# State scan: extra identity matmuls on the tensor engine in the spare columns of the transpose banks

A Trainium2 kernel in raw Bass, reviewed for correctness before it was run.

## The reference

~~~python
import numpy as np
import jax
import jax.numpy as jnp
def _softmax(x, axis=-1):
    return jax.nn.softmax(x, axis=axis)
def _gelu(x):
    return jax.nn.gelu(x, approximate=True)
def _silu(x):
    return jax.nn.silu(x)
def _sigmoid(x):
    return jax.nn.sigmoid(x)
def _layernorm(x, axis=-1, eps=1e-05):
    m = jnp.mean(x, axis=axis, keepdims=True)
    v = jnp.var(x, axis=axis, keepdims=True)
    return (x - m) / jnp.sqrt(v + eps)
def _scatter_add(tgt, idx, src, axis=0):
    return tgt.at[idx].add(src)
def _segment_sum(src, seg, n):
    return jax.ops.segment_sum(src, seg, n)
kernel_name = 'mk_adaln_d2_jaxref_r4_d32104'
def setup_inputs(seed: int=0):
    np.random.seed(seed)
    _w = jnp.asarray
    def _L0_attn_setup():
        import math
        import jax, jax.numpy as jnp
        import numpy as np
        E = 256
        H = 16
        D = E // H
        def _l2norm(t, eps=1e-12):
            n = jnp.sqrt(jnp.sum(t * t, axis=-1, keepdims=True))
            return t / jnp.maximum(n, eps)
        key = jax.random.key(seed)
        ks = jax.random.split(key, 10)
        s = 0.02
        x = jax.random.normal(ks[0], (2, 1024, E), dtype=jnp.float32)
        Wq = jax.random.normal(ks[1], (E, E), dtype=jnp.float32) * s
        Wk = jax.random.normal(ks[2], (E, E), dtype=jnp.float32) * s
        Wv = jax.random.normal(ks[3], (E, E), dtype=jnp.float32) * s
        Walpha = jax.random.normal(ks[4], (E, H), dtype=jnp.float32) * s
        Wbeta = jax.random.normal(ks[5], (E, H), dtype=jnp.float32) * s
        A_log = jnp.linspace(0.0, math.log(16.0), H).astype(jnp.float32)
        dt_bias = jnp.zeros((H,), dtype=jnp.float32)
        Wgate = jax.random.normal(ks[6], (E, E), dtype=jnp.float32) * s
        Wout = jax.random.normal(ks[7], (E, E), dtype=jnp.float32) * s
        rms_w = jnp.ones((D,), dtype=jnp.float32)
        return {'x': x, 'Wq': Wq, 'Wk': Wk, 'Wv': Wv, 'Walpha': Walpha, 'Wbeta': Wbeta, 'A_log': A_log, 'dt_bias': dt_bias, 'Wgate': Wgate, 'Wout': Wout, 'rms_w': rms_w}
    _L0_attn_in = _L0_attn_setup()
    def _L0_ffn_setup():
        import jax, jax.numpy as jnp
        import numpy as np
        B, S, D, E, H, K = (64, 512, 256, 32, 1024, 8)
        key = jax.random.key(seed)
        k0, k1, k2, k3 = jax.random.split(key, 4)
        x = jax.random.normal(k0, (B, S, D), jnp.float32)
        gate_w = jax.random.normal(k1, (E, D), jnp.float32) * (1.0 / np.sqrt(D))
        gate_b = jnp.zeros((E,), jnp.float32)
        w1 = jax.random.normal(k2, (E, D + 1, H), jnp.float32) * (1.0 / np.sqrt(D + 1))
        w2 = jax.random.normal(k3, (E, H + 1, D), jnp.float32) * (1.0 / np.sqrt(H + 1))
        return {'x': x, 'gate_w': gate_w, 'gate_b': gate_b, 'w1': w1, 'w2': w2}
    _L0_ffn_in = _L0_ffn_setup()
    _L0_c = _w((lambda *s: np.random.randn(*s).astype(np.float32) * 0.05)(2, 256))
    _L0_wmod = _w((lambda *s: np.random.randn(*s).astype(np.float32) * 0.05)(256, 6 * 256) * 256 ** (-0.5))
    def _L1_attn_setup():
        import jax, jax.numpy as jnp
        import numpy as np
        B, S, D = (2, 1024, 256)
        LOOKBACK = 64
        TOPK = 16
        CHUNK = 32
        NEG = -1e+30
        def _phrase_states(h):
            b, seq, d = h.shape
            hc = h.reshape(b, seq // CHUNK, CHUNK, d)
            pref = jnp.cumsum(hc, axis=2)
            denom = jnp.arange(1, CHUNK + 1, dtype=h.dtype).reshape(1, 1, CHUNK, 1)
            return (pref / denom).reshape(b, seq, d)
        def _shift1(x):
            return jnp.pad(x, ((0, 0), (1, 0), (0, 0)))[:, :-1]
        key = jax.random.key(seed)
        ks = jax.random.split(key, 11)
        s = 0.02
        inp = {'h': jax.random.normal(ks[0], (B, S, D), jnp.float32)}
        names = ['q_w', 'k_w', 'v_w', 'pk_w', 'pv_w']
        for i, n in enumerate(names):
            inp[n] = jax.random.normal(ks[1 + i], (D, D), jnp.float32) * s
            inp[n.replace('_w', '_b')] = jax.random.normal(ks[6 + i], (D,), jnp.float32) * s
        return inp
    _L1_attn_in = _L1_attn_setup()
    def _L1_ffn_setup():
        import jax, jax.numpy as jnp
        import numpy as np
        B, S, D = (2, 512, 256)
        DFF = 512
        E_FFN = 8
        E_ZERO = 4
        E_TOT = E_FFN + E_ZERO
        TOP_K = 2
        key = jax.random.key(seed)
        k1, k2, k3, k4 = jax.random.split(key, 4)
        x = jax.random.normal(k1, (B, S, D), dtype=jnp.float32)
        gate_w = jax.random.normal(k2, (E_TOT, D), dtype=jnp.float32) * (1.0 / np.sqrt(D))
        expert_bias = jnp.zeros((E_TOT,), dtype=jnp.float32)
        w1 = jax.random.normal(k3, (E_FFN, DFF, D), dtype=jnp.float32) * (1.0 / np.sqrt(D))
        w2 = jax.random.normal(k4, (E_FFN, D, DFF), dtype=jnp.float32) * (1.0 / np.sqrt(DFF))
        return {'x': x, 'gate_w': gate_w, 'expert_bias': expert_bias, 'w1': w1, 'w2': w2}
    _L1_ffn_in = _L1_ffn_setup()
    _L1_c = _w((lambda *s: np.random.randn(*s).astype(np.float32) * 0.05)(2, 256))
    _L1_wmod = _w((lambda *s: np.random.randn(*s).astype(np.float32) * 0.05)(256, 6 * 256) * 256 ** (-0.5))
    _d = {'L0_attn_x': _L0_attn_in['x'], 'L0_attn_Wq': _L0_attn_in['Wq'], 'L0_attn_Wk': _L0_attn_in['Wk'], 'L0_attn_Wv': _L0_attn_in['Wv'], 'L0_attn_Walpha': _L0_attn_in['Walpha'], 'L0_attn_Wbeta': _L0_attn_in['Wbeta'], 'L0_attn_A_log': _L0_attn_in['A_log'], 'L0_attn_dt_bias': _L0_attn_in['dt_bias'], 'L0_attn_Wgate': _L0_attn_in['Wgate'], 'L0_attn_Wout': _L0_attn_in['Wout'], 'L0_attn_rms_w': _L0_attn_in['rms_w'], 'L0_ffn_gate_w': _L0_ffn_in['gate_w'], 'L0_ffn_gate_b': _L0_ffn_in['gate_b'], 'L0_ffn_w1': _L0_ffn_in['w1'], 'L0_ffn_w2': _L0_ffn_in['w2'], 'L0_c': _L0_c, 'L0_wmod': _L0_wmod, 'L1_attn_q_w': _L1_attn_in['q_w'], 'L1_attn_q_b': _L1_attn_in['q_b'], 'L1_attn_k_w': _L1_attn_in['k_w'], 'L1_attn_k_b': _L1_attn_in['k_b'], 'L1_attn_v_w': _L1_attn_in['v_w'], 'L1_attn_v_b': _L1_attn_in['v_b'], 'L1_attn_pk_w': _L1_attn_in['pk_w'], 'L1_attn_pk_b': _L1_attn_in['pk_b'], 'L1_attn_pv_w': _L1_attn_in['pv_w'], 'L1_attn_pv_b': _L1_attn_in['pv_b'], 'L1_ffn_gate_w': _L1_ffn_in['gate_w'], 'L1_ffn_expert_bias': _L1_ffn_in['expert_bias'], 'L1_ffn_w1': _L1_ffn_in['w1'], 'L1_ffn_w2': _L1_ffn_in['w2'], 'L1_c': _L1_c, 'L1_wmod': _L1_wmod}
    _x0 = _d['L0_attn_x']
    _d['L0_attn_x'] = jax.random.normal(jax.random.fold_in(jax.random.key(seed), 1), (2, 4096, 256), dtype=_x0.dtype)
    del _x0
    return _d
def reference(L0_attn_x, L0_attn_Wq, L0_attn_Wk, L0_attn_Wv, L0_attn_Walpha, L0_attn_Wbeta, L0_attn_A_log, L0_attn_dt_bias, L0_attn_Wgate, L0_attn_Wout, L0_attn_rms_w, L0_ffn_gate_w, L0_ffn_gate_b, L0_ffn_w1, L0_ffn_w2, L0_c, L0_wmod, L1_attn_q_w, L1_attn_q_b, L1_attn_k_w, L1_attn_k_b, L1_attn_v_w, L1_attn_v_b, L1_attn_pk_w, L1_attn_pk_b, L1_attn_pv_w, L1_attn_pv_b, L1_ffn_gate_w, L1_ffn_expert_bias, L1_ffn_w1, L1_ffn_w2, L1_c, L1_wmod):
    def _L0_attn_ref(x, Wq, Wk, Wv, Walpha, Wbeta, A_log, dt_bias, Wgate, Wout, rms_w):
        import math
        import jax, jax.numpy as jnp
        import numpy as np
        E = 256
        H = 16
        D = E // H
        def _l2norm(t, eps=1e-12):
            n = jnp.sqrt(jnp.sum(t * t, axis=-1, keepdims=True))
            return t / jnp.maximum(n, eps)
        b, s, _ = x.shape
        q = (x @ Wq).reshape(b, s, H, D)
        k = (x @ Wk).reshape(b, s, H, D)
        v = (x @ Wv).reshape(b, s, H, D)
        q = _l2norm(q) / math.sqrt(D)
        k = _l2norm(k)
        dt = jax.nn.softplus(x @ Walpha + dt_bias)
        alpha = jnp.exp(-jnp.exp(A_log) * dt)
        beta = jax.nn.sigmoid(x @ Wbeta)
        qT = jnp.moveaxis(q, 1, 0)
        kT = jnp.moveaxis(k, 1, 0)
        vT = jnp.moveaxis(v, 1, 0)
        aT = jnp.moveaxis(alpha, 1, 0)
        bT = jnp.moveaxis(beta, 1, 0)
        state0 = jnp.zeros((b, H, D, D), dtype=x.dtype)
        def step(state, inp):
            q_t, k_t, v_t, a_t, b_t = inp
            state = a_t[..., None, None] * state
            stored = jnp.einsum('bhij,bhj->bhi', state, k_t)
            delta = b_t[..., None] * (v_t - stored)
            state = state + jnp.einsum('bhi,bhj->bhij', delta, k_t)
            o_t = jnp.einsum('bhij,bhj->bhi', state, q_t)
            return (state, o_t)
        qs = jnp.swapaxes(qT, 1, 2).swapaxes(1, 1)
        _, outs = jax.lax.scan(step, state0, (qT, kT, vT, aT, bT))
        out = jnp.moveaxis(outs, 0, 1)
        var = jnp.mean(out * out, axis=-1, keepdims=True)
        out = out * jax.lax.rsqrt(var + 1e-06) * rms_w
        out = out.reshape(b, s, E)
        gate = jax.nn.silu(x @ Wgate)
        return out * gate @ Wout
    def _L0_ffn_ref(x, gate_w, gate_b, w1, w2):
        import jax, jax.numpy as jnp
        import numpy as np
        B, S, D, E, H, K = (64, 512, 256, 32, 1024, 8)
        b, s, d = x.shape
        logits = jnp.einsum('bsd,ed->bse', x, gate_w) + gate_b
        probs = jax.nn.softmax(logits, axis=-2)
        vals_t, idx_t = jax.lax.top_k(probs.transpose(0, 2, 1), K)
        vals = vals_t.transpose(0, 2, 1)
        idx = idx_t.transpose(0, 2, 1)
        flat_idx = idx.reshape(b, K * E)
        tok = jnp.take_along_axis(x, flat_idx[:, :, None], axis=1)
        tok = tok.reshape(b, K, E, d)
        merged = jnp.einsum('bked,bke->bed', tok, vals)
        ones = jnp.ones(merged.shape[:-1] + (1,), merged.dtype)
        h = jnp.einsum('bei,eih->beh', jnp.concatenate([merged, ones], -1), w1)
        h = jax.nn.gelu(h, approximate=False)
        o = jnp.einsum('bej,ejo->beo', jnp.concatenate([h, ones], -1), w2)
        out_tok = jnp.einsum('beo,bke->bkeo', o, vals).reshape(b, K * E, d)
        out = jnp.zeros_like(x).at[jnp.arange(b)[:, None], flat_idx].add(out_tok)
        return out
    def _L1_attn_ref(h, q_w, q_b, k_w, k_b, v_w, v_b, pk_w, pk_b, pv_w, pv_b):
        import jax, jax.numpy as jnp
        import numpy as np
        B, S, D = (2, 1024, 256)
        LOOKBACK = 64
        TOPK = 16
        CHUNK = 32
        NEG = -1e+30
        def _phrase_states(h):
            b, seq, d = h.shape
            hc = h.reshape(b, seq // CHUNK, CHUNK, d)
            pref = jnp.cumsum(hc, axis=2)
            denom = jnp.arange(1, CHUNK + 1, dtype=h.dtype).reshape(1, 1, CHUNK, 1)
            return (pref / denom).reshape(b, seq, d)
        def _shift1(x):
            return jnp.pad(x, ((0, 0), (1, 0), (0, 0)))[:, :-1]
        b, seq, d = h.shape
        scale = 1.0 / np.sqrt(d)
        q = h @ q_w.T + q_b
        k = h @ k_w.T + k_b
        v = h @ v_w.T + v_b
        ph = _phrase_states(h)
        pk = ph @ pk_w.T + pk_b
        pv = ph @ pv_w.T + pv_b
        k_prev, v_prev = (_shift1(k), _shift1(v))
        pk_prev, pv_prev = (_shift1(pk), _shift1(pv))
        seq_score = jnp.einsum('bsd,bsd->bs', q, k_prev) * scale
        phr_score = jnp.einsum('bsd,bsd->bs', q, pk_prev) * scale
        k_pad = jnp.pad(k, ((0, 0), (LOOKBACK, 0), (0, 0)))
        t_idx = jnp.arange(seq)
        def step(_, l):
            kl = jax.lax.dynamic_slice_in_dim(k_pad, l, seq, axis=1)
            sc = jnp.einsum('bsd,bsd->bs', q, kl) * scale
            valid = t_idx + l >= LOOKBACK
            return (None, jnp.where(valid[None, :], sc, NEG))
        _, scores = jax.lax.scan(step, None, jnp.arange(LOOKBACK))
        scores = jnp.moveaxis(scores, 0, -1)
        top_sc, top_l = jax.lax.top_k(scores, TOPK)
        gidx = jnp.clip(t_idx[None, :, None] - LOOKBACK + top_l, 0, seq - 1)
        sem_v = jax.vmap(lambda vb, ib: vb[ib])(v, gidx)
        all_sc = jnp.concatenate([seq_score[..., None], top_sc, phr_score[..., None]], axis=-1)
        all_v = jnp.concatenate([v_prev[:, :, None, :], sem_v, pv_prev[:, :, None, :]], axis=2)
        w = jax.nn.softmax(all_sc, axis=-1)
        out = jnp.einsum('bsn,bsnd->bsd', w, all_v)
        return jnp.where(t_idx[None, :, None] > 0, out, jnp.zeros((), out.dtype))
    def _L1_ffn_ref(x, gate_w, expert_bias, w1, w2):
        import jax, jax.numpy as jnp
        import numpy as np
        B, S, D = (2, 512, 256)
        DFF = 512
        E_FFN = 8
        E_ZERO = 4
        E_TOT = E_FFN + E_ZERO
        TOP_K = 2
        logits = jnp.einsum('btd,ed->bte', x, gate_w) + expert_bias
        topk_logits, topk_idx = jax.lax.top_k(logits, TOP_K)
        topk_w = jax.nn.softmax(topk_logits, axis=-1)
        onehot = jax.nn.one_hot(topk_idx, E_TOT, dtype=x.dtype)
        w = jnp.einsum('btk,btke->bte', topk_w, onehot)
        w_ffn = w[..., :E_FFN]
        w_zero = jnp.sum(w[..., E_FFN:], axis=-1)
        h = jax.nn.silu(jnp.einsum('btd,efd->btef', x, w1))
        y = jnp.einsum('btef,edf->bted', h, w2)
        out = jnp.einsum('bte,bted->btd', w_ffn, y) + w_zero[..., None] * x
        return out
    x = L0_attn_x
    mod = (_silu(L0_c) @ L0_wmod).reshape(L0_c.shape[0], 6, 1, -1)
    sa, ca, ga, sb, cb, gb = (mod[:, 0], mod[:, 1], mod[:, 2], mod[:, 3], mod[:, 4], mod[:, 5])
    ga = (2 * (ga >= 0) - 1) * jnp.maximum(jnp.abs(ga), 0.25)
    gb = (2 * (gb >= 0) - 1) * jnp.maximum(jnp.abs(gb), 0.25)
    h = _layernorm(x, axis=-1) * (1 + ca) + sa
    x = x + ga * _L0_attn_ref(h, L0_attn_Wq, L0_attn_Wk, L0_attn_Wv, L0_attn_Walpha, L0_attn_Wbeta, L0_attn_A_log, L0_attn_dt_bias, L0_attn_Wgate, L0_attn_Wout, L0_attn_rms_w)
    h = _layernorm(x, axis=-1) * (1 + cb) + sb
    x = x + gb * _L0_ffn_ref(h, L0_ffn_gate_w, L0_ffn_gate_b, L0_ffn_w1, L0_ffn_w2)
    mod = (_silu(L1_c) @ L1_wmod).reshape(L1_c.shape[0], 6, 1, -1)
    sa, ca, ga, sb, cb, gb = (mod[:, 0], mod[:, 1], mod[:, 2], mod[:, 3], mod[:, 4], mod[:, 5])
    ga = (2 * (ga >= 0) - 1) * jnp.maximum(jnp.abs(ga), 0.25)
    gb = (2 * (gb >= 0) - 1) * jnp.maximum(jnp.abs(gb), 0.25)
    h = _layernorm(x, axis=-1) * (1 + ca) + sa
    x = x + ga * _L1_attn_ref(h, L1_attn_q_w, L1_attn_q_b, L1_attn_k_w, L1_attn_k_b, L1_attn_v_w, L1_attn_v_b, L1_attn_pk_w, L1_attn_pk_b, L1_attn_pv_w, L1_attn_pv_b)
    h = _layernorm(x, axis=-1) * (1 + cb) + sb
    x = x + gb * _L1_ffn_ref(h, L1_ffn_gate_w, L1_ffn_expert_bias, L1_ffn_w1, L1_ffn_w2)
    return x
_drawn_inputs = setup_inputs
def setup_inputs(seed=0):
    import zlib
    import numpy as np
    out = dict(_drawn_inputs(seed))
    spreads = {'L0_attn_dt_bias': (0.0, 2.0),
     'L0_attn_rms_w': (1.0, 0.6),
     'L0_ffn_gate_b': (0.0, 2.0),
     'L1_ffn_expert_bias': (0.0, 0.1)}
    factors = {'L0_attn_Wq': 3.264,
     'L0_attn_Wk': 3.261,
     'L0_attn_Wv': 3.229,
     'L0_attn_Walpha': 8.0,
     'L0_attn_Wbeta': 8.0,
     'L0_attn_A_log': 7.64,
     'L0_attn_Wgate': 3.28,
     'L0_attn_Wout': 3.217,
     'L0_ffn_gate_w': 7.767,
     'L0_ffn_w1': 6.168,
     'L0_ffn_w2': 5.5,
     'L0_c': 2.708,
     'L0_wmod': 2.803,
     'L1_attn_q_w': 2.742,
     'L1_attn_q_b': 47.215,
     'L1_attn_k_w': 2.76,
     'L1_attn_k_b': 64.0,
     'L1_attn_v_b': 6.784,
     'L1_attn_pk_w': 8.0,
     'L1_attn_pk_b': 64.0,
     'L1_attn_pv_w': 8.0,
     'L1_attn_pv_b': 64.0}
    for name, (base, spread) in spreads.items():
        noise = np.random.default_rng([zlib.crc32(name.encode()), seed]).standard_normal(out[name].shape)
        drawn = base * np.exp(spread * noise) if base else spread * noise
        out[name] = jnp.asarray(drawn.astype(out[name].dtype))
    for name, factor in factors.items():
        out[name] = (out[name] * factor).astype(out[name].dtype)
    return out
~~~

## The kernel before

This version passed the check below.

Parts that the change does not touch are left out, as marked.

~~~python
import concourse.bass as bass
from concourse import mybir
from concourse.alu_op_type import AluOpType as ALU
from contextlib import ExitStack
F32 = mybir.dt.float32
ACT = mybir.ActivationFunctionType
AX = mybir.AxisListType
AP = bass.AP
BATCH, SEQ, DIM = 2, 4096, 256
TOKENS = BATCH * SEQ
P = 128
HALVES = DIM // P
HEADS, HEAD = 16, 16
CHUNK = 16
GROUPS = TOKENS // (P * CHUNK)
GROUPS_PER_BATCH = GROUPS // BATCH
CHUNKS = TOKENS // CHUNK
MODS = 6 * DIM
MOD_SA, MOD_CA, MOD_GA, MOD_SB, MOD_CB, MOD_GB = range(6)
START = 1
def at(signals):
    return signals + START
class Semaphores:
# ... lines 24 to 26 left out
    def __call__(self, name):
        self.all.append(self.nc.alloc_semaphore(self.prefix + name))
        return self.all[-1]
    def from_zero(self, name):
        self.unstarted.append(self.nc.alloc_semaphore(self.prefix + name))
# ... lines 32 to 62 left out
def build_modulation(nc, d):
    with ExitStack() as ctx:
        sb = lambda name, shape: ctx.enter_context(nc.sbuf_tensor(name, shape, F32))
# ... lines 66 to 71 left out
        out_ps = ctx.enter_context(nc.psum_tensor("mod_ps", [BATCH, 2, 4 * 512], F32))
# ... lines 73 to 157 left out
PROJ = 4 * DIM + 2 * HEADS
AB = 2 * HEADS
TILE_CHUNKS = P // CHUNK
TILES_OF_GROUP = CHUNK
TILES = TOKENS // P
PAIRS = CHUNK * CHUNK * HEADS
UNITS, WIDTH = 4, 64
QUAD = P // UNITS
# ... lines 166 to 171 left out
def build_delta_chunks(nc, d, gamma_last):
    T = CHUNK
    LN = 4
    LAST_A = TILES + 3
    B_AT, C_LAG = TILES_OF_GROUP + 4, TILES_OF_GROUP + 20
    GAMMA_AT = 6
    ITERATIONS = TILES + C_LAG + 1
    PAIR_ROW = 2 * PAIRS // T
    V, K, Q = 0, DIM, 2 * DIM
    with ExitStack() as ctx:
        sb = lambda name, shape: ctx.enter_context(nc.sbuf_tensor("dc_" + name, shape, F32))
        ps = lambda name, shape: ctx.enter_context(nc.psum_tensor("dc_" + name, shape, F32))
# ... lines 184 to 242 left out
        CONSTS = 16 * (5 + 4 * BATCH)
# ... lines 244 to 247 left out
        with nc.Block() as block:
            @block.sync
            def _(sync):
# ... lines 251 to 279 left out
                sync.dma_start(weights[:, :, :], d["w_proj"].rearrange("(k p) n -> p k n", p=P)).then_inc(consts, 16)
                sync.dma_start(ident[:, :], d["ident"]).then_inc(consts, 16)
                sync.dma_start(dt_bias[:, :], d["dt_bias"].partition_broadcast(P)).then_inc(consts, 16)
                sync.dma_start(rate[:, 0, :], d["A_log"].partition_broadcast(P)).then_inc(consts, 16)
# ... lines 284 to 337 left out
            def _(pe):
                pe.wait_ge(consts, at(CONSTS))
                def turn(n):
# ... lines 341 to 346 left out
                    for k in range(HALVES):
                        mm = pe.transpose(t1_ps[:, k * P:(k + 1) * P], x[n // LN % 2][:, n % LN, k * P:(k + 1) * P], ident[:, :])
                    mm.then_inc(turned, 1)
                def project(n, to, columns, done):
                    for k in range(HALVES):
                        mm = pe.matmul(to, hT[n % 2][:, k, :], weights[:, k, columns], start=(k == 0), stop=(k == HALVES - 1), skip_group_check=True)
                    mm.then_inc(done, 1)
                def project_vk(n):
# ... lines 355 to 365 left out
                def turn_rows(n):
# ... lines 367 to 369 left out
                    for a, at_column in enumerate((Q, K)):
                        for k in range(HALVES):
                            mm = pe.transpose(t2_ps[:, (a * HALVES + k) * P:(a * HALVES + k + 1) * P], rows[n % 3][:, at_column + k * P:at_column + (k + 1) * P], ident[:, :])
                    mm.then_inc(t2_done, 1)
                def multiply_pairs(n):
# ... lines 375 to 377 left out
                    for half in range(HALVES):
                        for par in range(2):
                            for r in range(4):
                                for j in range(4):
                                    lines, tokens = slice(32 * r, 32 * r + 32), slice(32 * j, 32 * j + 32)
                                    to = pair_ps[tokens, r, :].rearrange("p (a n h q t) -> p a n h q t", a=2, n=2, h=HALVES, q=2)[:, :, n % 2, half, par, :]
                                    mm = pe.matmul(to, kz[n % 2][lines, par, half, tokens], qkT[n % 2][lines, :, half, tokens], start=True, stop=True, skip_group_check=True)
                    mm.then_inc(paired, 1)
                def turn_last(g, solves):
# ... lines 387 to 389 left out
                    for k in range(HALVES):
                        mm = pe.transpose(solve_ps[:, k * P:(k + 1) * P], last[:, k * 8:(k + 1) * 8, :].rearrange("p h j -> p (h j)"), ident[:, :])
                    mm.then_inc(last_turned, 1)
                def solve(c, copies):
# ... lines 394 to 398 left out
                    for h in range(HEADS):
                        for j in range(4):
                            tokens = slice(32 * j, 32 * j + 32)
                            mm = pe.matmul(solve_ps[tokens, :].rearrange("p (a f) -> p a f", a=2)[:, :, h * HEAD:(h + 1) * HEAD],
                                           blocks[c % 2][tokens, h, :, :].rearrange("p c t -> p (c t)"), sides[c % 2][tokens, :, h * HEAD:(h + 1) * HEAD],
                                           start=True, stop=True, skip_group_check=True)
                    mm.then_inc(tile_solved, 1)
                turn(0)
# ... lines 407 to 529 left out
            def _(vec):
# ... lines 531 to 657 left out
                def eliminate(g, r):
# ... lines 659 to 666 left out
                    if r == T - 2:
                        seq_b.tell(ins, solved, g + 1)
                    else:
                        seq_b.done(ins)
                def weigh_queries(g, step):
                    if step == 0:
                        seq_b.wait()
                        seq_b.done(vec.tensor_tensor(qkd[:, :], qkd[:, :], decay[:, :], ALU.mult))
                    else:
                        seq_b.wait()
                        seq_b.tell(vec.tensor_tensor(rows_of_pairs(qkd), rows_of_pairs(qkd), over_rows(1), ALU.mult), qkd_ready, g + 1)
# ... lines 678 to 713 left out
BATCH_TILES = SEQ // P
def build_state_scan(nc, d, gamma_last):
    N = TILE_CHUNKS
    with ExitStack() as ctx:
        sb = lambda name, shape: ctx.enter_context(nc.sbuf_tensor("ss_" + name, shape, F32))
        ps = lambda name, shape: ctx.enter_context(nc.psum_tensor("ss_" + name, shape, F32))
        sem = Semaphores(nc, ctx, "ss_")
        both = range(2)
        ident = sb("ident", [P, P])
        block_mask = sb("block_mask", [P, WIDTH])
        wq_rows = [sb(f"wq_rows{i}", [P, BATCH, 2, DIM]) for i in both]
# ... lines 725 to 729 left out
        state = [sb(f"state{b}", [P, HALVES, WIDTH]) for b in range(BATCH)]
        turn_ps = [ps(f"turn_ps{i}", [P, HALVES, 2 * P]) for i in both]
        read_ps = [ps(f"read_ps{b}", [P, 512]) for b in range(BATCH)]
        write_ps = [ps(f"write_ps{b}", [P, HALVES, 512]) for b in range(BATCH)]
# ... lines 734 to 736 left out
        out_done = [sem(f"out_done{i}") for i in both]
        turned, wq_low, wq_high, gammas_ready = map(sem, ("turned", "wq_low", "wq_high", "gammas_ready"))
        state_read = [sem(f"state_read{b}") for b in range(BATCH)]
        u_ready = [sem(f"u_ready{b}") for b in range(BATCH)]
# ... lines 741 to 746 left out
        PAIR = BATCH_TILES // 2
        WQ_LOADS = 2 * BATCH * 16
        LOADS = 2 * UNITS * BATCH * 16
        STORES = BATCH * 16
        uqs_v = d["uqs"].rearrange("u a t c f -> (u a t) c f")
        SETS = BATCH * 2
        TURN_AT, COPY_AT, TAKE_AT = 1, 2, 7
# ... lines 754 to 758 left out
        with nc.Block() as block:
            @block.sync
            def _(sync):
                sync.dma_start(ident[:, :], d["ident"]).then_inc(consts, 16)
                sync.dma_start(block_mask[:, :], d["block_mask"]).then_inc(consts, 16)
                sync.wait_ge(cleared, at(4))
                def load_wq(tile, i):
                    for b in range(BATCH):
                        sync.dma_start(wq_rows[i][:, b, 0, :], vw_v[b, bass.ds(tile, 1), :, DIM:2 * DIM].rearrange("a p f -> (a p) f")).then_inc(wq_in[i], 16)
                        sync.dma_start(wq_rows[i][:, b, 1, :], vw_v[b, bass.ds(tile, 1), :, 3 * DIM:4 * DIM].rearrange("a p f -> (a p) f")).then_inc(wq_in[i], 16)
                def load(tile, i):
                    for b in range(BATCH):
                        for u in range(UNITS):
                            sync.dma_start(k_rows[i][rows_of(u), b, :, :],
                                           vw_c[b, bass.ds(tile, 1), :, :, 2 * DIM + unit_column(u):2 * DIM + unit_column(u) + WIDTH].rearrange("a t c f -> (a t) c f")).then_inc(rows_in[i], 16)
                            sync.dma_start(u_rows[i][rows_of(u), b, :, :],
                                           vw_c[b, bass.ds(tile, 1), :, :, unit_column(u):unit_column(u) + WIDTH].rearrange("a t c f -> (a t) c f")).then_inc(rows_in[i], 16)
                def store(tile, i):
                    for b in range(BATCH):
                        sync.dma_start(uqs_v[:, bass.ds(tile * N + b * (CHUNKS // BATCH), N), :], solved[i][:, b, :, :]).then_inc(out_done[i], 16)
                def tile_pair(ii, left):
                    for i in both:
                        tile = ii * 2 + i
                        for b in range(BATCH):
                            sync.wait_ge(state_written[b], at((tile + 1) * N))
                        if left > 3 + i:
                            load_wq(tile + 3, 1 - i)
                        if left > 2 + i:
                            load(tile + 2, i)
                        store(tile, i)
                for i in both:
                    load_wq(i, i)
                    load(i, i)
                sync.wait_ge(turned, at(SETS))
                load_wq(2, 0)
                with sync.Fori(0, PAIR - 2) as ii:
                    tile_pair(ii, 6)
                tile_pair(PAIR - 2, 4)
                tile_pair(PAIR - 1, 2)
                for i in both:
                    sync.wait_ge(out_done[i], at(PAIR * STORES))
            @block.tensor
            def _(pe):
                pe.wait_ge(consts, at(32))
                def turn(tile, i, pair, n, k):
                    if n == 0 and k == 0:
                        pe.wait_ge(wq_in[i], at((pair + 1) * WQ_LOADS))
                    if n >= 2 and k == 0:
                        pe.wait_ge(wq_low, at(tile * SETS + n - 1))
                        pe.wait_ge(wq_high, at(tile * SETS + n - 1))
                    mm = pe.transpose(turn_ps[n % 2][:, k, 0:P], wq_rows[i][:, n // 2, n % 2, k * P:(k + 1) * P], ident[:, :])
                    if k == HALVES - 1:
                        mm.then_inc(turned, 1)
                def tile_pair(ii, more):
                    for i in both:
                        tile = ii * 2 + i
                        pe.wait_ge(wq_low, at((tile + 1) * SETS))
                        pe.wait_ge(wq_high, at((tile + 1) * SETS))
                        for c in range(N):
                            turning = TURN_AT <= c < TURN_AT + SETS and (more or i == 0)
                            for b in range(BATCH):
                                pe.wait_ge(state_ready[b], at(tile * N + c + 1))
                                for u in range(UNITS):
                                    k = u % HALVES
                                    mm = pe.matmul(read_ps[b][u * QUAD:(u + 1) * QUAD, 0:WIDTH], wq[i][:, b, u, c, :], state[b][:, k, :], start=True, stop=True, skip_group_check=True)
                                mm.then_inc(state_read[b], 1)
                            if turning:
                                turn(tile + 1, 1 - i, ii + i, c - TURN_AT, 0)
                            for b in range(BATCH):
                                pe.wait_ge(decay_ready[b], at(tile * N + c + 1))
                                pe.wait_ge(u_ready[b], at(tile * N + c + 1))
                                for u in range(UNITS):
                                    k = u % HALVES
                                    mm = pe.matmul(write_ps[b][side_of(u), k, 0:WIDTH], k_rows[i][rows_of(u), b, c, :], solved[i][rows_of(u), b, c, :], start=False, stop=True, skip_group_check=True)
                                mm.then_inc(state_written[b], 1)
                            if turning:
                                turn(tile + 1, 1 - i, ii + i, c - TURN_AT, 1)
                for b in range(BATCH):
                    pe.wait_ge(state_ready[b], at(1))
                    for k in range(HALVES):
                        mm = pe.matmul(write_ps[b][:, k, 0:WIDTH], ident[:, :], state[b][:, k, :], start=True, stop=True, skip_group_check=True)
                mm.then_inc(primed, 1)
                for n in range(SETS):
                    for k in range(HALVES):
                        turn(0, 0, 0, n, k)
                with pe.Fori(0, PAIR - 1) as ii:
                    tile_pair(ii, more=True)
                tile_pair(PAIR - 1, more=False)
            @block.scalar
            def _(act):
                def copy_turned(tile, i, n):
                    act.wait_ge(turned, at(tile * SETS + n + 1))
                    act.copy(wq[i][side_of(0), n // 2, 0:HALVES, :, n % 2 * CHUNK:(n % 2 + 1) * CHUNK],
                             turn_ps[n % 2][side_of(0), :, 0:P].rearrange("p k (c t) -> p k c t", c=N)).then_inc(wq_low, 1)
                def tile_pair(ii, more):
                    for i in both:
                        tile = ii * 2 + i
                        act.wait_ge(gammas_ready, at((tile + 1) * BATCH))
                        for c in range(N):
                            for b in range(BATCH):
                                act.wait_ge(state_ready[b], at(tile * N + c + 1))
                                for k in range(HALVES):
                                    ins = act.activation(write_ps[b][:, k, 0:WIDTH], state[b][:, k, :], ACT.Copy, scale=gammas[i][:, b, k, c:c + 1])
                                ins.then_inc(decay_ready[b], 1)
                            if COPY_AT <= c < COPY_AT + SETS and (more or i == 0):
                                copy_turned(tile + 1, 1 - i, c - COPY_AT)
                act.wait_ge(cleared, at(4))
                for n in range(SETS):
                    copy_turned(0, 0, n)
                act.wait_ge(primed, at(1))
                with act.Fori(0, PAIR - 1) as ii:
                    tile_pair(ii, more=True)
                tile_pair(PAIR - 1, more=False)
            @block.vector
            def _(vec):
                for i in both:
                    vec.memset(u_rows[i][:, :, :, :], 0.0).then_inc(cleared, 1)
                    vec.memset(wq[i][:, :, :, :, :], 0.0).then_inc(cleared, 1)
                for b in range(BATCH):
                    vec.memset(state[b][:, :, :], 0.0).then_inc(state_ready[b], 1)
                vec.wait_ge(consts, at(32))
                def take_gammas(tile, i, used):
                    for b in range(BATCH):
                        vec.wait_ge(decay_ready[b], at(used * N))
                        vec.tensor_copy(gammas[i][:, b, :, :], gamma_last[:, :, bass.ds(tile * N + b * (CHUNKS // BATCH), N)]).then_inc(gammas_ready, 1)
                def copy_turned(tile, i, n):
                    vec.wait_ge(turned, at(tile * SETS + n + 1))
                    vec.tensor_copy(wq[i][side_of(HALVES), n // 2, HALVES:UNITS, :, n % 2 * CHUNK:(n % 2 + 1) * CHUNK],
                                    turn_ps[n % 2][side_of(HALVES), :, 0:P].rearrange("p k (c t) -> p k c t", c=N)).then_inc(wq_high, 1)
                def tile_pair(ii, more):
                    for i in both:
                        tile = ii * 2 + i
                        vec.wait_ge(rows_in[i], at((ii + 1) * LOADS))
                        vec.wait_ge(out_done[i], at(ii * STORES))
                        for c in range(N):
                            for b in range(BATCH):
                                vec.wait_ge(state_read[b], at(tile * N + c + 1))
                                vec.tensor_tensor(solved[i][:, b, c, :], u_rows[i][:, b, c, :], read_ps[b][:, 0:WIDTH], ALU.subtract).then_inc(u_ready[b], 1)
                            if c == TAKE_AT and (more or i == 0):
                                take_gammas(tile + 1, 1 - i, tile)
                            for b in range(BATCH):
                                vec.wait_ge(state_written[b], at(tile * N + c + 1))
                                vec.tensor_tensor(state[b][:, :, :], write_ps[b][:, :, 0:WIDTH],
                                                  block_mask[:, :].unsqueeze(1).broadcast_to([P, HALVES, WIDTH]), ALU.mult).then_inc(state_ready[b], 1)
                            if COPY_AT <= c < COPY_AT + SETS and (more or i == 0):
                                copy_turned(tile + 1, 1 - i, c - COPY_AT)
                take_gammas(0, 0, 0)
                for n in range(SETS):
                    copy_turned(0, 0, n)
                with vec.Fori(0, PAIR - 1) as ii:
                    tile_pair(ii, more=True)
                tile_pair(PAIR - 1, more=False)
BATCH_TILES = SEQ // P
def flat(tile):
    return tile.rearrange("p t f -> p (t f)")
def build_delta_outputs(nc, d):
    T = CHUNK
    LATE = T // 2
    VEC_STEPS = 13
    FIRST_LOADS = 16 * (1 + 2 * UNITS)
    with ExitStack() as ctx:
        sb = lambda name, shape: ctx.enter_context(nc.sbuf_tensor("do_" + name, shape, F32))
        ps = lambda name, shape: ctx.enter_context(nc.psum_tensor("do_" + name, shape, F32))
        sem = Semaphores(nc, ctx, "do_")
        ident = sb("ident", [P, P])
        w_out = sb("w_out", [P, HALVES, DIM])
        rms_w = sb("rms_w", [P, HEAD])
# ... lines 926 to 945 left out
        with nc.Block() as block:
            @block.sync
            def _(sync):
                sync.dma_start(ident[:, :], d["ident"]).then_inc(consts, 16)
                sync.dma_start(w_out[:, :, :], d["w_out"].rearrange("(k p) n -> p k n", p=P)).then_inc(consts, 16)
                sync.dma_start(rms_w[:, :], d["rms_w"].partition_broadcast(P)).then_inc(consts, 16)
# ... lines 952 to 972 left out
            def _(act):
                with act.Fori(0, GROUPS // 2) as r:
                    for parity in both:
# ... lines 976 to 980 left out
                        for j in range(T):
                            act.wait_ge(turned, at(g * T + j + 1))
                            act.wait_ge(projected, at(g * T + j - 1 if j >= 2 else g * T))
                            act.copy(flat(oT[j % 2][:, :, :]), tr_ps[j % 2][:, 0:2 * P]).then_inc(oT_ready, 1)
            @block.gpsimd
# ... lines 986 to 994 left out
            def _(pe):
                pe.wait_ge(consts, at(48))
                with pe.Fori(0, GROUPS // 2) as r:
                    for parity in both:
                        g = r * 2 + parity
                        for lag in range(T):
                            pe.wait_ge(product_ready, at(g * T + lag + 1))
                            for t in range(T - LATE, T, 2):
                                if t + 1 < lag:
                                    continue
                                skip = 1 if t < lag else 0
                                to = (t - (T - LATE) + skip) * DIM
                                mm = pe.matmul(late_ps[:, to:to + (2 - skip) * DIM], ident[:, :], scratch[lag % 2][:, (t + skip - lag) * DIM:(t + 2 - lag) * DIM],
                                               start=(lag == 0), stop=(lag == t + 1), skip_group_check=True)
                            mm.then_inc(summed, 1)
                        pe.wait_ge(o_ready, at(g + 1))
                        for j in range(T + 1):
                            if j < T:
                                pe.wait_ge(oT_ready, at(g * T + j - 1 if j >= 2 else g * T))
                                for k in range(HALVES):
                                    mm = pe.transpose(tr_ps[j % 2][:, k * P:(k + 1) * P], o[parity][:, j, k * P:(k + 1) * P], ident[:, :])
                                mm.then_inc(turned, 1)
                            if j > 0:
                                i = j - 1
                                pe.wait_ge(oT_ready, at(g * T + i + 1))
                                pe.wait_ge(y_used, at(g * T + i - 1 if i >= 2 else g * T))
                                for k in range(HALVES):
                                    mm = pe.matmul(y_ps[i % 2][:, 0:DIM], oT[i % 2][:, k, :], w_out[:, k, :], start=(k == 0), stop=(k == HALVES - 1))
                                mm.then_inc(projected, 1)
            @block.vector
            def _(vec):
                vec.wait_ge(consts, at(48))
                with vec.Fori(0, GROUPS // 2) as r:
                    for parity in both:
# ... lines 1029 to 1034 left out
                        for lag in range(T):
                            n = T - lag
                            m = view(qkd[parity][:, :], [DIM + 1, n], [T, HEADS], [0, HEAD], offset=lag)
                            seq.wait()
                            vec.wait_ge(summed, at(g * T + lag - 1 if lag >= 2 else g * T))
                            seq.tell(vec.tensor_tensor(heads4(sc[lag % 2][:, 0:n, :]), heads4(u[parity][:, 0:n, :]), m, ALU.mult), product_ready, g * T + lag + 1)
                            if lag < T - LATE:
# ... lines 1042 to 1067 left out
EXPERTS, TOP, HIDDEN = 32, 8, 1024
HC = HIDDEN // P
def build_token_choice(nc, d, merged, chosen):
    T = CHUNK
    Q = 4
    QUADS = T // Q
    ALL_QUADS = GROUPS * QUADS
    WAYS = P // EXPERTS
    with ExitStack() as ctx:
        sb = lambda name, shape: ctx.enter_context(nc.sbuf_tensor("tc_" + name, shape, F32))
        ps = lambda name, shape: ctx.enter_context(nc.psum_tensor("tc_" + name, shape, F32))
        sem = Semaphores(nc, ctx, "tc_")
        both = range(2)
        ident = sb("ident", [P, P])
        stack = sb("stack", [P, EXPERTS])
        gate_w = sb("gate_w", [P, HALVES, EXPERTS])
# ... lines 1084 to 1111 left out
        CONSTS = 16 * (4 + BATCH + 4 * BATCH)
        sem.start()
        with nc.Block() as block:
            @block.sync
            def _(sync):
# ... lines 1117 to 1120 left out
                load_x(0)
                sync.dma_start(ident[:, :], d["ident"]).then_inc(consts, 16)
                sync.dma_start(stack[:, :], d["stack"]).then_inc(consts, 16)
                sync.dma_start(gate_w[:, :, :], d["gate0_wT"].rearrange("(k p) n -> p k n", p=P)).then_inc(consts, 16)
# ... lines 1125 to 1134 left out
            def _(pe):
                pe.wait_ge(consts, at(CONSTS))
                for b in range(BATCH):
                    for k in range(HALVES):
                        mm = pe.matmul(mg_ps[0:EXPERTS, 0, 0, b:b + 1], gate_w[:, k, :], mod_T[:, b, 0, k:k + 1], start=(k == 0), stop=(k == HALVES - 1), skip_group_check=True)
                mm.then_inc(shifted, 1)
                def turn(q, half):
# ... lines 1142 to 1145 left out
                    for k in range(HALVES):
                        for t in range(2):
                            mm = pe.transpose(tr_ps[n % 2][:, (k * 2 + t) * P:(k * 2 + t + 1) * P], h[:, q // QUADS, q % QUADS * Q + half * 2 + t, k * P:(k + 1) * P], ident[:, :])
                    mm.then_inc(turned, 1)
                def route(q):
# ... lines 1151 to 1164 left out
                for b in range(BATCH):
                    pe.wait_ge(chosen_ready, at(b + 1))
                    for gg in range(GROUPS_PER_BATCH):
# ... lines 1168 to 1170 left out
                        for j in range(T):
                            mm = pe.transpose(ch_ps[n % 2][:, j * EXPERTS:(j + 1) * EXPERTS],
                                              chosen[:, b, gg * P * T + j:(gg + 1) * P * T:T], ident[0:EXPERTS, 0:EXPERTS])
                        mm.then_inc(chosen_turned, 1)
                    tiles = GROUPS_PER_BATCH * T
# ... lines 1176 to 1178 left out
                    for n in range(tiles):
                        way = n % WAYS
                        mm = pe.matmul(part_ps[way * EXPERTS:(way + 1) * EXPERTS, 0:DIM], chosen_T[:, n, :], h[:, b * GROUPS_PER_BATCH + n // T, n % T, :],
                                       start=(n < WAYS), stop=(n >= tiles - WAYS), skip_group_check=True)
                    mm.then_inc(part_done, 1)
                    pe.wait_ge(part_ready, at(b + 1))
# ... lines 1185 to 1187 left out
                    for k in range(HALVES):
                        pe.matmul(mg_ps[:, 0, k, :], part[:, k * P:(k + 1) * P], stack[:, :], start=True, stop=True, skip_group_check=True)
                        mm = pe.matmul(mg_ps[:, 1, k, :], shift[:, b, k * P:(k + 1) * P], weight_of[:, b, :], start=True, stop=True, skip_group_check=True)
                    mm.then_inc(summed, 1)
            @block.scalar
# ... lines 1193 to 1232 left out
            def _(vec):
# ... lines 1234 to 1253 left out
                def peak(b):
                    vec.wait_ge(logits_out, at((b + 1) * ALL_QUADS // BATCH))
                    vec.tensor_reduce(stat[:, b, 0:1], probs[:, b, :], AX.X, ALU.max, negate=True).then_inc(peak_ready, 1)
                def choose(b):
                    vec.wait_ge(exp_done, at(b + 1))
# ... lines 1259 to 1268 left out
                    seq.wait()
                    seq.done(vec.tensor_scalar(weight_of[:, b, :], ident[0:EXPERTS, 0:EXPERTS], stat[:, b, 3:4], None, ALU.mult))
                def merge(b):
                    vec.wait_ge(part_done, at(b + 1))
# ... lines 1273 to 1292 left out
def build_experts(nc, d, merged, expert_out):
    SET = 4
    ROUNDS = EXPERTS // SET
    QUAD_ROWS = P // SET
    MEMBERS = SET * BATCH
    with ExitStack() as ctx:
        sb = lambda name, shape: ctx.enter_context(nc.sbuf_tensor("ex_" + name, shape, F32))
        ps = lambda name, shape: ctx.enter_context(nc.psum_tensor("ex_" + name, shape, F32))
# ... lines 1301 to 1322 left out
        with nc.Block() as block:
# ... lines 1324 to 1349 left out
            def _(pe):
                pe.wait_ge(consts, at(48))
                pe.wait_ge(picked_ready, at(2))
                for r in range(ROUNDS):
# ... lines 1354 to 1357 left out
                    for n in range(HIDDEN // 512):
                        for k in range(HALVES):
                            for j in range(SET):
                                mm = pe.matmul(rows_ps[s][quad(j), n * 512:(n + 1) * 512], picked[:, k, r * SET + j, :], w1[s][j][:, k, n * 512:(n + 1) * 512],
                                               start=(k == 0), stop=(k == HALVES - 1), skip_group_check=True)
                    mm.then_inc(up_done, 1)
                    pe.wait_ge(rows_ready, at(r + 1))
# ... lines 1365 to 1409 left out
def build_scatter(nc, d, chosen, expert_out):
    T = CHUNK
    with ExitStack() as ctx:
        sb = lambda name, shape: ctx.enter_context(nc.sbuf_tensor("sc_" + name, shape, F32))
        ps = lambda name, shape: ctx.enter_context(nc.psum_tensor("sc_" + name, shape, F32))
# ... lines 1415 to 1424 left out
        PAIRS_OF_TILES = T // 2
        ROUNDS = GROUPS // 2
        sem.start()
        with nc.Block() as block:
# ... lines 1429 to 1451 left out
            def _(pe):
                with pe.Fori(0, ROUNDS) as r:
                    for i in range(2):
                        g = r * 2 + i
                        pe.wait_ge(copied, at((g + 1) * 2))
                        for jj in range(PAIRS_OF_TILES):
                            n = g * PAIRS_OF_TILES + jj
                            pe.wait_ge(y_used, at(n - 1 if jj >= 2 else g * PAIRS_OF_TILES))
                            for s in range(2):
                                j = jj * 2 + s
# ... lines 1462 to 1475 left out
WINDOW, TOPK, PHRASE = 64, 16, 32
SPAN = WINDOW + P
NT = 4
STEP = NT * P
STEPS = SEQ // STEP
ALL_STEPS = BATCH * STEPS
NEG = -1e30
TAKEN = -3e38
FFN_EXPERTS, ALL_EXPERTS, DFF = 8, 12, 512
FC = DFF // P
PICKS = 2
SLOT_TILES = PICKS * TILES + FFN_EXPERTS
SLOTS = SLOT_TILES * P
ZERO_TILES = 4
NO_SLOT = float(1 << 20)
INT = mybir.dt.uint32
# ... lines 1492 to 1505 left out
def build_window_attention(nc, d, logits):
    NORM_STEPS, CARRY_STEPS = 16, 1
    MOMENT_STEPS, SCALE_STEPS = 10, 6
    VEC_STEPS = 54 + MOMENT_STEPS + SCALE_STEPS
    WIDE = 8
    with ExitStack() as ctx:
        sb = lambda name, shape, dt=F32: ctx.enter_context(nc.sbuf_tensor("wa_" + name, shape, dt))
        ps = lambda name, shape: ctx.enter_context(nc.psum_tensor("wa_" + name, shape, F32))
# ... lines 1514 to 1554 left out
        PH, MAX, WPH, SUM, INV = range(5)
# ... lines 1556 to 1568 left out
        CONSTS = 16 * 15
        CLEARED = 8
# ... lines 1571 to 1573 left out
        with nc.Block() as block:
# ... lines 1575 to 1617 left out
            def _(pe):
# ... lines 1619 to 1629 left out
                def wide(it, i, n):
                    pe.wait_ge(wide_out, at(it * WIDE + n - 1 if n >= 2 else it * WIDE))
                    bank = wide_ps[n % 2]
                    if n < HALVES:
# ... lines 1634 to 1643 left out
                def values(it, j):
                    pe.wait_ge(v_used, at(it * NT + j - 1 if j >= 2 else it * NT))
                    for which, src in ((0, hT), (1, phT)):
                        for k in range(HALVES):
# ... lines 1648 to 1650 left out
                def score(it, i, j):
                    pe.wait_ge(sc_used, at(it * NT + j - 1 if j >= 2 else it * NT))
                    for k in range(HALVES):
                        pe.matmul(sc_ps[j % 2][:, 0:SPAN], qT[i][:, k, j * P:(j + 1) * P], kT[i][:, k, j * P:j * P + SPAN], start=(k == 0), stop=(k == HALVES - 1))
# ... lines 1655 to 1807 left out
            def _(vec):
# ... lines 1809 to 1843 left out
                def step(it, n, r, front, norm):
# ... lines 1845 to 1868 left out
                    def weigh(j):
                        i = j % 2
                        vec.wait_ge(near_done, at(it * NT + j + 1))
                        vec.wait_ge(probs_turned, at(it * NT + j - 1 if j >= 2 else it * NT))
                        seq.tell(vec.scalar_tensor_tensor(probs[i][:, 2 * P - SPAN:], exps[j][:, 0, :], 1.0, exps[j][:, 1, :], ALU.mult, ALU.subtract,
                                                            accum_out=one[j][:, SUM:SUM + 1]), probs_ready, it * NT + j + 1)
# ... lines 1875 to 1930 left out
def build_slots(nc, d, route):
    E = FFN_EXPERTS
    logits, shares, pass_w, slots, tile_expert = (route[n] for n in ("logits", "shares", "pass_w", "slots", "tile_expert"))
    with ExitStack() as ctx:
        sb = lambda name, shape, dt=F32: ctx.enter_context(nc.sbuf_tensor("sl_" + name, shape, dt))
        ps = lambda name, shape: ctx.enter_context(nc.psum_tensor("sl_" + name, shape, F32))
# ... lines 1937 to 1965 left out
        with nc.Block() as block:
# ... lines 1967 to 1978 left out
            def _(pe):
                pe.wait_ge(consts, at(80))
                pe.wait_ge(either_ready, at(1))
                pe.matmul(rank_ps[:, :, :], before[:, :], either[:, :, :], start=True, stop=True)
                pe.matmul(total_ps[:, :, :], ones[:, :], either[:, :, :], start=True, stop=True).then_inc(counted, 1)
            @block.vector
            def _(vec):
# ... lines 1986 to 2068 left out
def build_dispatch(nc, d, route):
    slots = route["slots"]
    with ExitStack() as ctx:
        sb = lambda name, shape, dt=F32: ctx.enter_context(nc.sbuf_tensor("dp_" + name, shape, dt))
# ... lines 2073 to 2080 left out
        ROUNDS = ALL_STEPS // 2
# ... lines 2082 to 2117 left out
def build_slot_experts(nc, d, route):
    tile_expert = route["tile_expert"]
    AHEAD = 2
    with ExitStack() as ctx:
        sb = lambda name, shape, dt=F32: ctx.enter_context(nc.sbuf_tensor("se_" + name, shape, dt))
        ps = lambda name, shape: ctx.enter_context(nc.psum_tensor("se_" + name, shape, F32))
# ... lines 2124 to 2140 left out
        ROUNDS = SLOT_TILES // (2 * AHEAD)
# ... lines 2142 to 2145 left out
        with nc.Block() as block:
            @block.sync
            def _(sync):
                sync.dma_start(ident[:, :], d["ident"]).then_inc(consts, 16)
                for i in range(2 * AHEAD):
                    sync.dma_start(xs[i][:, :], slot_rows(d["xs"], i)).then_inc(xs_in[i], 16)
                def round_of(r, more):
                    for i in range(2 * AHEAD):
                        tile = r * (2 * AHEAD) + i
# ... lines 2155 to 2253 left out
def build_combine(nc, d, route):
    slots, shares, pass_w = route["slots"], route["shares"], route["pass_w"]
    VEC_STEPS, PREPARE_STEPS = 30, 2
    with ExitStack() as ctx:
        sb = lambda name, shape, dt=F32: ctx.enter_context(nc.sbuf_tensor("cb_" + name, shape, dt))
# ... lines 2259 to 2271 left out
        ROUNDS = ALL_STEPS // 2
# ... lines 2273 to 2337 left out
def build_mixture(nc, d, logits):
    with ExitStack() as ctx:
        sb = lambda name, shape, dt=F32: ctx.enter_context(nc.sbuf_tensor("mx_" + name, shape, dt))
# ... lines 2341 to 2349 left out
def build_program(nc, d):
    build_modulation(nc, d)
    with nc.sbuf_tensor("gamma_last", [P, HALVES, CHUNKS], F32) as gamma_last:
# ... lines 2353 to 2355 left out
    with ExitStack() as ffn:
        chosen = ffn.enter_context(nc.sbuf_tensor("chosen", [EXPERTS, BATCH, SEQ], F32))
        merged = ffn.enter_context(nc.sbuf_tensor("merged", [P, HALVES, EXPERTS, BATCH], F32))
        expert_out = ffn.enter_context(nc.sbuf_tensor("expert_out", [EXPERTS, BATCH, DIM], F32))
# ... lines 2360 to 2362 left out
    with nc.sbuf_tensor("logits", [P, TILES, ALL_EXPERTS], F32) as logits:
        build_window_attention(nc, d, logits)
        build_mixture(nc, d, logits)
def constants():
# ... lines 2367 to 2375 left out
    tables = {
        "ident": np.eye(P),
        "block_mask": np.tile(np.kron(np.eye(WIDTH // HEAD), np.ones((HEAD, HEAD))), (P // WIDTH, 1)),
        "ident_pair": np.tile(np.eye(WIDTH), (P // WIDTH, 1)),
# ... lines 2380 to 2388 left out
        "tile_starts": np.tile(P * np.arange(TILES), (P, 1)),
        "slot_tiles": np.tile(np.arange(SLOT_TILES), (P, 1)),
        "members": (np.arange(P)[:, None] // 32 == np.arange(8)[None] // BATCH) & (np.arange(P)[:, None] % 32 == np.arange(8)[None] % BATCH),
        "stack": np.tile(np.eye(EXPERTS), (P // EXPERTS, 1)),
        "numbers": np.tile(np.arange(ALL_EXPERTS), (P, 1)),
    }
    return {name: np.ascontiguousarray(table, dtype=np.float32) for name, table in tables.items()}
def kernel(**inputs):
# ... lines 2397 to 2421 left out
    for name, value in layouts.items():
        value = np.ascontiguousarray(value)
        arrays[f"in_{name}"] = value
        d[name] = nc.dram_tensor(f"in_{name}", value.shape, F32, kind="ExternalInput").ap()
# ... lines 2426 to 2431 left out
    for name, shape in scratch.items():
        d[name] = nc.dram_tensor(f"scratch_{name}", shape, F32, kind="Internal").ap()
    d["out"] = nc.dram_tensor("out", (TOKENS, DIM), F32, kind="ExternalOutput").ap()
# ... lines 2435 to 2438 left out
~~~

## The change

The recurrence in `build_state_scan` leaves the tensor engine idle while the scalar and vector engines produce the next state, so its clock can drop. The change issues two identity-by-identity matmuls per chunk step to keep the array active, and nothing reads their result. They write the unused columns `P:2 * P` of `turn_ps`. `fill` picks the bank being turned at that step and otherwise bank 0, and an added wait on `wq_low` and `wq_high` protects bank 0 once the turning steps are over.

~~~diff
--- before.py
+++ after.py
@@ -808,8 +808,11 @@
                         pe.wait_ge(wq_high, at(tile * SETS + n - 1))
                     mm = pe.transpose(turn_ps[n % 2][:, k, 0:P], wq_rows[i][:, n // 2, n % 2, k * P:(k + 1) * P], ident[:, :])
                     if k == HALVES - 1:
                         mm.then_inc(turned, 1)
+                def fill(c):
+                    bank = (c - TURN_AT) % 2 if TURN_AT <= c < TURN_AT + SETS else 0
+                    pe.matmul(turn_ps[bank][:, 0, P:2 * P], ident[:, :], ident[:, :], start=True, stop=True, skip_group_check=True)
                 def tile_pair(ii, more):
                     for i in both:
                         tile = ii * 2 + i
                         pe.wait_ge(wq_low, at((tile + 1) * SETS))
@@ -823,8 +826,12 @@
                                     mm = pe.matmul(read_ps[b][u * QUAD:(u + 1) * QUAD, 0:WIDTH], wq[i][:, b, u, c, :], state[b][:, k, :], start=True, stop=True, skip_group_check=True)
                                 mm.then_inc(state_read[b], 1)
                             if turning:
                                 turn(tile + 1, 1 - i, ii + i, c - TURN_AT, 0)
+                            if c == TURN_AT + SETS and (more or i == 0):
+                                pe.wait_ge(wq_low, at((tile + 1) * SETS + SETS - 1))
+                                pe.wait_ge(wq_high, at((tile + 1) * SETS + SETS - 1))
+                            fill(c)
                             for b in range(BATCH):
                                 pe.wait_ge(decay_ready[b], at(tile * N + c + 1))
                                 pe.wait_ge(u_ready[b], at(tile * N + c + 1))
                                 for u in range(UNITS):
@@ -832,8 +839,9 @@
                                     mm = pe.matmul(write_ps[b][side_of(u), k, 0:WIDTH], k_rows[i][rows_of(u), b, c, :], solved[i][rows_of(u), b, c, :], start=False, stop=True, skip_group_check=True)
                                 mm.then_inc(state_written[b], 1)
                             if turning:
                                 turn(tile + 1, 1 - i, ii + i, c - TURN_AT, 1)
+                            fill(c)
                 for b in range(BATCH):
                     pe.wait_ge(state_ready[b], at(1))
                     for k in range(HALVES):
                         mm = pe.matmul(write_ps[b][:, k, 0:WIDTH], ident[:, :], state[b][:, k, :], start=True, stop=True, skip_group_check=True)
~~~

## The check

The check is the build for the chip, then a run in the instruction-level simulator with its race detector on. The run must end, and the outputs must be finite and agree with the reference within bounds. The ways it can end:

A. it passes
B. a data race: two accesses to the same memory (SBUF, PSUM or DRAM) that nothing orders, a PSUM bank conflict among them
C. a semaphore race: a wait that different increments can meet, or an increment or clear that is not ordered with a wait and can change what the wait sees
D. deadlock or hang: instructions wait on each other for ever, whether the build finds the cycle, the simulator stops, or the run times out
E. NaN or inf turns up in an output or on the way
F. wrong values: finite, but they differ from the reference by more than the check allows
G. a read of memory that was never written or still holds another tile's data, or an access out of bounds
H. the build refuses the kernel: no space, an operand or instruction that the hardware rules do not allow, or a check of the builder such as low-precision accumulation
I. the chip stops the program with an error

## The review, before the run

**Layout.** `turn_ps[i]` is `[P, HALVES, 2 * P]` in F32, which is 2 KiB per partition, one whole bank. A fill writes `[:, 0, P:2 * P]` on all 128 partitions. The copies read `[side, :, 0:P]`. The bytes are disjoint but the bank is shared. The Trainium skill's PSUM page makes bank and 32-partition quadrant the unit of collision, with disjoint columns included, so each fill must be ordered against both copies of its bank.

**Start of a tile, c = 0.** The engine has waited for `wq_low` and `wq_high` at `(tile+1)*SETS`. All earlier copies are done and bank 0 is free. Safe.

**First fill, c = 1..4.** It follows `turn(..., 0)` in the same bank. For n = 0 and 1 the tile-start wait covers it. For n = 2 and 3 the wait for `n - 1` copies covers the bank's previous set. Safe.

**c = 5..7.** Fills use bank 0, last read by copy n = 2. The new wait for `(tile+1)*SETS + 3` covers copies 0, 1 and 2 on both engines. Copy n = 3 reads bank 1. Safe.

**Second fill, c = 1..4.** This place deserves the least trust. The order on the tensor engine is: write matmuls (`state_written`), `turn(..., 1)` with `mm.then_inc(turned, 1)`, then `fill(c)` into that same bank. The fill carries no increment and comes after the signal that releases the copies.

- Vector copy of n = c-1: it runs at vector step c+1, after `state_written[b]` at `tile*N + c + 2`. Those matmuls follow the fill in the in-order queue. Ordered.
- Scalar copy of n = c-1: it runs at scalar step c+1. Its waits are `state_ready[b]` at `tile*N + c + 2` and `turned` at `(tile+1)*SETS + c`. That `state_ready` value comes from the vector step c, which waits for `state_read` and `state_written` of step c, issued before the fill. `turned` is incremented by the transpose just before the fill. The scalar engine never waits on `state_read` or on `state_written`. No chain reaches the fill.

With tile 0 and c = 1, the second `fill(1)` writes bank 0 on all quadrants. `copy_turned(1, 1, 0)` on the scalar engine reads bank 0 on `side_of(0)`. Nothing orders the two. The same holds for n = 1, 2 and 3, and for every tile that turns.

In practice the copy starts late: a vector op and the step's decay activations come first. The fill has therefore probably finished by then. That is timing rather than ordering, and a detector based on ordering will report it. A detector that compares only bytes or simulated times could stay silent.

**Written-bits.** `start=True` clears the bank's bits but not its data. The transposes do not accumulate, so their values survive. The accumulating `write_ps` is in other banks.

**Deadlock.** The new wait at c = 5 needs copies through n = 2. Scalar and vector make these at their own c = 4, after inputs that the tensor engine has already supplied. The guard `(more or i == 0)` matches the copies. No cycle.

**Semaphores.** No increments were added. Both new waits are on single-producer counters with monotone targets.

**Operands.** F32 identity by F32 identity, 128 columns, within one bank. `ident` is loaded before `pe.wait_ge(consts, at(32))` passes. `fill` repeats its own address only on one in-order engine.

**End of block.** The final fill signals nobody, so its read of `ident` relies on the block's exit to finish before SBUF is reused. This is a smaller doubt of the same class.

**Numerics.** No output depends on the filler columns.

Chances: A 25, B 68, C 1, D 2, E 0.5, F 1, G 1, H 1, I 0.5.

Forecast: B.

## The result

The version failed with a data race.

~~~text
PsumBankConflict: PSUM bank conflict (core 0): Activation READ(ss_turn_ps0) and the earlier PE WRITE(ss_turn_ps0) both use PSUM bank 0, partitions 0-31, and nothing orders them: the earlier instruction is PE instruction #9030 and engine Activation is only synchronized with PE instructions through #9029. Two engines may not access one 2048-byte PSUM bank within the same 32-partition quadrant at the same time, reads included and whether or not their bytes overlap (here partitions 0-127 on PE and 0-63 on Activation): the bank is one single-ported RAM per partition and the hardware does not arbitrate. On trn2 the NEFF runs to completion and NRT reports TRAINIUM_NC_ERROR_TYPE_PSUM_COLLISION (NRT_EXEC_COMPLETED_WITH_ERR, code 1004), a colliding read can return corrupted data and a colliding Activation or DVE write is mostly dropped; measured for every pairing of a PE write, an Activation read or write and a DVE read or write in one block, clean across quadrants and across banks. Order the two with a semaphore wait, or put them on different banks. (neuron-cc's scheduler fences such pairs, in a pass concourse does not run; Tile serializes the accesses to each PSUM bank.)
Prior Instruction I-15670 :  PE Matmult out=[dt.float32@ss_turn_ps0_set+128:[[512, 128], [1, 128]]] in=[dt.float32@ss_ident_set:[[128, 128], [1, 128]], dt.float32@ss_ident_set:[[128, 128], [1, 128]]] start_tensor_calc=True stop_tensor_calc=True tile_size=(128, 128) tile_position=(0, 0) 
Current Instruction I-16552 : ACT TensorCopy wait:S[ss_turned]>=R[Activation_tmp_16549] out=[dt.float32@ss_wq1_set:[[2048, 64], [32, 16], [1, 16]]] in=[dt.float32@ss_turn_ps0_set:[[512, 64], [256, 2], [1, 128]]]  update:S[ss_wq_low]++1
~~~

## The repair

A later version passed the same check. Against the failing version:

~~~diff
--- before.py
+++ after.py
@@ -834,19 +834,20 @@
                             for b in range(BATCH):
                                 pe.wait_ge(decay_ready[b], at(tile * N + c + 1))
                                 pe.wait_ge(u_ready[b], at(tile * N + c + 1))
                                 for u in range(UNITS):
                                     k = u % HALVES
                                     mm = pe.matmul(write_ps[b][side_of(u), k, 0:WIDTH], k_rows[i][rows_of(u), b, c, :], solved[i][rows_of(u), b, c, :], start=False, stop=True, skip_group_check=True)
                                 mm.then_inc(state_written[b], 1)
                             if turning:
                                 turn(tile + 1, 1 - i, ii + i, c - TURN_AT, 1)
-                            fill(c)
+                            else:
+                                fill(c)
                 for b in range(BATCH):
                     pe.wait_ge(state_ready[b], at(1))
                     for k in range(HALVES):
                         mm = pe.matmul(write_ps[b][:, k, 0:WIDTH], ident[:, :], state[b][:, k, :], start=True, stop=True, skip_group_check=True)
                 mm.then_inc(primed, 1)
                 for n in range(SETS):
                     for k in range(HALVES):
                         turn(0, 0, 0, n, k)
                 with pe.Fori(0, PAIR - 1) as ii:
~~~

## Why

**The fault.** In a turning step the tensor engine runs these lines in this order:

`turn(tile + 1, 1 - i, ii + i, c - TURN_AT, 1)`
`fill(c)`

The first ends with `mm.then_inc(turned, 1)`, the signal that releases both copies of that set. The second then writes `turn_ps[bank][:, 0, P:2 * P]`. For `TURN_AT <= c < TURN_AT + SETS`, `bank` is the bank just turned. The fill carries no increment, so no engine can wait for it directly.

**Reading the message.** The current instruction is an Activation copy into `ss_wq1` that waits on `ss_turned` with a register value, so it belongs to a `Fori` trip. The destination `wq[1 - i]` is `wq1`, so i = 0. Its output shows no offset. A row of `wq1` has 2048 elements, so set n = 2 would show +1024. The set is therefore n = 0, and since `n = c - TURN_AT` it was turned at c = 1.

The prior instruction is a 128 by 128 product of `ss_ident` with itself at `ss_turn_ps0_set+128`, which is a fill in columns `P:2 * P` of bank 0. It is PE #9030, and Activation is ordered only through #9029. The latest tensor-engine work that the copy is tied to is the transpose that raised `turned`, so #9029 is that transpose and #9030 is the second `fill(1)`.

**No other chain.** Before the copy of n = 0, at its own step 2, the scalar engine waits for `state_ready[b]` at `tile*N + 3`. The vector engine raises that at its step 1, after `state_written` for step 1, whose matmuls precede the transpose and the fill. The bytes are disjoint (`P:2 * P` against `0:P`), but both accesses use partitions 0-31 of one bank.

**The repair.** `else:` before the second `fill(c)` drops that fill when `turning` is true. In a turning step the last write to the bank is now the transpose that increments `turned`. The first fill comes before that transpose on the same in-order engine. Each copy's wait on `turned` therefore orders it after every earlier fill of its bank.

The second fills that remain are safe.

- At c = 0 the fill follows the tile-start waits for all four copies and precedes the next turn of bank 0.
- At c = 5 to 7 it follows the waits on `wq_low` and `wq_high` for three copies, which include n = 2, the last reader of bank 0 for that tile.
- In the last tile `turning` is false throughout, and no copy is left to run.

This is a cure: the unordered access is gone, and the repaired version passed. The kept waits at `c == TURN_AT + SETS` and the first fill are not the cause.

**Not settled.** The run stopped at its first conflict. Sets n = 1, 2 and 3 follow the same order by the code, but no report shows them. The vector copies are ordered by their wait on the next step's `state_written`; the failing version gives no separate verdict on them.

## On a chip

Yes, if the fill and the copy overlap in time: by the Trainium skill's PSUM page, a TensorE write and a ScalarE read in one bank and quadrant raise `PSUM_COLLISION` (status 1004) even on disjoint columns, and the read mostly returns wrong data. That data would go into `wq` and from there into the recurrence. How often the two overlap in this kernel is not shown; the copy comes after a vector operation and the step's decay activations, which makes an overlap less likely but does not rule it out.

## The review in hindsight

The review was right in letter and place. The deciding step was the question of what orders the second fill in a turning step, asked separately for each reader. "The fill carries no increment and comes after the signal that releases the copies" is what the message reports, with the order ending at #9029 and the fill at #9030.

Following the scalar engine's waits back to `state_written` of step c, "issued before the fill", closed the other path in that step. The review also named `copy_turned(1, 1, 0)` on bank 0 and the second `fill(1)`; the set and the fill agree with the message.

It left 25 on a pass because a detector might compare only bytes or simulated times. The checker goes by ordering and by bank. The smaller doubt about the last fill of the block did not matter to the check: the repair keeps that fill and passes.

## What to carry to other kernels

When filler or warm-up work is added to an engine, find the signal that releases each shared PSUM bank to its readers and check that the new write stands before that signal or behind a wait for the readers it releases. Check also that the write waits for readers left from the bank's earlier use. Unused columns give no protection, because the conflict is counted per bank and 32-partition quadrant. Trace the order for each reading engine separately: one may be covered by a later wait while another has no chain at all.
